# A change to a kernel

A Trainium2 kernel in raw Bass. Each change is traced through the code before it is run; then its result is given, and at the end why.

## The inputs

From the reference program:

~~~python
kernel_name = 'mk_xattn_seq_d2_seqx_r4_d5dc71'
~~~

The reference program's inputs, by name, type and shape:

~~~text
x: float32 [8, 512, 256]
ctx_1024: float32 [8, 512, 256]
L0_xattn_ln1_g: float32 [256]
L0_xattn_ln1_b: float32 [256]
L0_xattn_ln2_g: float32 [256]
L0_xattn_ln2_b: float32 [256]
L0_xattn_ln3_g: float32 [256]
L0_xattn_ln3_b: float32 [256]
L0_xattn_a1_wq: float32 [256, 256]
L0_xattn_a1_wk: float32 [256, 256]
L0_xattn_a1_wv: float32 [256, 256]
L0_xattn_a1_wo: float32 [256, 256]
L0_xattn_a1_bo: float32 [256]
L0_xattn_a2_wq: float32 [256, 256]
L0_xattn_a2_wk: float32 [256, 256]
L0_xattn_a2_wv: float32 [256, 256]
L0_xattn_a2_wo: float32 [256, 256]
L0_xattn_a2_bo: float32 [256]
L0_xattn_ff_w1: float32 [256, 2048]
L0_xattn_ff_b1: float32 [2048]
L0_xattn_ff_w2: float32 [1024, 256]
L0_xattn_ff_b2: float32 [256]
L0_xattn_d_q1: float32 [1]
L0_xattn_d_k1: float32 [1]
L0_xattn_d_v1: float32 [1]
L0_xattn_d_w1: float32 [1]
L0_xattn_d_q2: float32 [1]
L0_xattn_d_k2: float32 [1]
L0_xattn_d_v2: float32 [1]
L0_xattn_d_w2: float32 [1]
L1_xattn_sa_wq: float32 [256, 256]
L1_xattn_sa_bq: float32 [256]
L1_xattn_sa_wk: float32 [256, 256]
L1_xattn_sa_bk: float32 [256]
L1_xattn_sa_wv: float32 [256, 256]
L1_xattn_sa_bv: float32 [256]
L1_xattn_sa_wo: float32 [256, 256]
L1_xattn_sa_bo: float32 [256]
L1_xattn_ca_wq: float32 [256, 256]
L1_xattn_ca_bq: float32 [256]
L1_xattn_ca_wk: float32 [256, 256]
L1_xattn_ca_bk: float32 [256]
L1_xattn_ca_wv: float32 [256, 256]
L1_xattn_ca_bv: float32 [256]
L1_xattn_ca_wo: float32 [256, 256]
L1_xattn_ca_bo: float32 [256]
L1_xattn_ln1_g: float32 [256]
L1_xattn_ln1_b: float32 [256]
L1_xattn_ln2_g: float32 [256]
L1_xattn_ln2_b: float32 [256]
L1_xattn_ln3_g: float32 [256]
L1_xattn_ln3_b: float32 [256]
L1_xattn_router_w: float32 [256, 8]
L1_xattn_router_b: float32 [8]
L1_xattn_e_w1: float32 [8, 256, 1024]
L1_xattn_e_b1: float32 [8, 1024]
L1_xattn_e_w2: float32 [8, 1024, 256]
L1_xattn_e_b2: float32 [8, 256]
~~~

## The kernel

This version passes the check below. Parts that the changes do not touch are left out, as marked.

~~~python
import collections
from contextlib import ExitStack
import concourse.bass as bass
from concourse import mybir
ALU = mybir.AluOpType
ACT = mybir.ActivationFunctionType
AX = mybir.AxisListType
F32 = mybir.dt.float32
BF16 = mybir.dt.bfloat16
F16 = mybir.dt.float16
U32 = mybir.dt.uint32
I32 = mybir.dt.int32
P = 128
NBATCH, N, D, H = 8, 512, 256, 16
DH = D // H
KT = D // P
NT = N // P
HG = 4
NG = H // HG
SLOT = P // HG
FF = 4 * D
FT = FF // P
NE = 8
NTILES = NBATCH * NT
# ... lines 25 to 27 left out
WSLOTS = 4
# ... lines 29 to 35 left out
Q_PART = [0, 0, 1, 0, 2, 1]
K_PART = [0, 1, 0, 2, 0, 1]
PAIR_ROWS = DH * len(Q_PART)
SHIFT_ROWS = 3
UNITS = NG * NT * 2
# ... lines 41 to 46 left out
MEANS = {
    "S": "scores_filled", "M": "rowmax_found", "nb": "exp_bias_ready", "E": "probs_ready", "R": "rowsum_inverted",
    "Q": "probs_quantised", "T": "transposes_filled", "ev": "probs_t_ready", "AV": "quantised_sums_filled",
    "do": "quantised_out_drained", "A": "max_scores_filled", "am": "max_taken", "ms": "max_split", "MT": "max_turned",
    "mt": "max_rows_ready", "B": "shifted_scores_filled", "E2": "exp_ready", "AV2": "exact_sums_filled",
    "n1": "sums_turned_and_inverted", "n2": "sums_scaled", "n3": "exact_out_ready", "xT": "x_turned", "dT": "xT_ready",
    "cT": "ctx_turned", "dc": "cT_ready", "k": "k_filled", "dk": "k_drained", "q": "q_filled", "dq": "q_drained",
    "v": "v_filled", "dv": "v_rounded", "dV": "v_exact_ready", "y": "projection_filled", "dy": "residual_added",
    "g": "gate_filled", "dg": "gate_drained", "ge": "gelu_ready", "w": "value_filled", "dw": "product_ready",
# ... lines 56 to 60 left out
ON = {"PE": "S T AV A MT B AV2 xT cT k q v y g w z",
      "DVE": "M nb R ev am n1 n3 st dy dz ki qi vi dV dw",
      "ACT": "E do mt E2 dT dc dk dq dv dg ge",
      "POOL": "Q ms n2 rs xn gb bi spk spq",
# ... lines 65 to 92 stand in the diff
def due(kind, B, s):
    if kind in ("y", "dy"):
# ... lines 95 to 101 left out
        for which, m in line:
# ... lines 103 to 137 left out
def program_steps():
    room, part_line = rooms()
    steps = {}
    def step(kind, B, s, n, *behind):
        steps[(kind, B, s, n)] = [b for b in behind if b] + ([(kind, B, s, n - 1)] if n else [])
    def xn_left(kind, B, s):
        if (kind, B, s) not in room["xn"]:
# ... lines 145 to 148 left out
        if (B, s) not in room[name]:
# ... lines 150 to 155 left out
        which = name[0]
# ... lines 157 to 177 left out
    def project(B, s, which):
        a, stage = ("dc" if s in (1, 4) and which != "q" else "dT"), quant_before(B, s) if s < 2 else exact_before(B, s)
# ... lines 180 to 189 left out
        for m in range(KT):
# ... lines 191 to 201 left out
            if s >= 3:
                for i in range(3):
                    step("sp" + which, B, s, 3 * m + i, ("d" + which, B, s, m), i and ("sp" + which, B, s, 3 * m + i - 1))
                step("ps" + which, B, s, m, ("sp" + which, B, s, 3 * m + 2), stage and ("pk" + which, *stage, m))
                step("pk" + which, B, s, m, ("ps" + which, B, s, m), stage and ("B", *stage, 16 * m + 15))
        if s < 2:
# ... lines 208 to 218 stand in the diff
        return line[at - 1][1:] if at else None
    def exact_before(B, s):
# ... lines 221 to 226 left out
        return line[at - 1][1:] if at else None
    def quantised(B, s):
# ... lines 229 to 241 stand in the diff
                step("E", B, s, 2 * u + h, ("nb", B, s, u), 2 * u + h and ("E", B, s, 2 * u + h - 1), u >= 2 and ("Q", B, s, 2 * u - 4 + h))
# ... lines 243 to 257 stand in the diff
        same = lambda kind, n: ahead and ((kind, *ahead, n) if ahead[1] >= 3 else None)
        for n in range(NT * NG * HG):
            g = n // 16
            step("A", B, s, n, *([("pkk", B, s, n // 32), ("pkq", B, s, n // 32)] if n % 32 == 0 else []),
                 ("A", B, s, n - 1) if n else None, ("am", B, s, n - 2) if n >= 2 else tail("E", 2 * UNITS - 1))
            step("am", B, s, n, ("A", B, s, n), n % 16 == 0 and g >= 2 and ("ms", B, s, g - 2))
        for g in range(NG):
            step("ms", B, s, g, ("am", B, s, 16 * g + 15))
            step("MT", B, s, g, ("ms", B, s, g))
            step("mt", B, s, g, ("MT", B, s, g), g >= 2 and ("mr", B, s, g - 2))
# ... lines 268 to 283 stand in the diff
        turn(B, 0, [("xn", B, 0, 1)])
        for which in "kqv":
# ... lines 286 to 312 left out
        for which in "kqv":
# ... lines 314 to 324 left out
        norm(B, 5)
        step("ST", B, 5, 0, ("gb", B, 5, 1))
# ... lines 327 to 335 stand in the diff
    return (DRAINED_BY[kind], B, s, n // pieces_of(kind, s))
def program_order():
# ... lines 338 to 346 left out
    for e in steps:
        if not left[e]:
            waiting[ENGINE[e[0]]].append(e)
    free = dict.fromkeys(ON, 0.0)
# ... lines 351 to 355 left out
        kind, B, s, n = e
        best = None
        for bank in (7, 6):
# ... lines 359 to 367 left out
        kind, B, s, n = e
# ... lines 369 to 371 left out
    while len(order) < len(steps):
# ... lines 373 to 390 left out
        kind, B, s, n = e
        if kind in SERIAL_JOBS and n % pieces_of(kind, s) == 0:
            bank = bank_for(e)[0]
            held[bank] = e
            bank_of[e] = bank
        if kind in ("S", "A") and n == 0:
# ... lines 397 to 404 left out
        free[engine] = t + takes(*e)
        ended[e] = free[engine] + (LANDS[kind] if kind in LANDS else 0.0)
        order.append(e)
        for f in followers[e]:
            left[f] -= 1
            ready[f] = max(ready[f], ended[e] + (HOP if ENGINE[f[0]] != engine else 0.0))
            if not left[f]:
                waiting[ENGINE[f[0]]].append(f)
    return order, bank_of
def bank_table(order, bank_of):
    held, banks, waits_for = {}, {}, {}
# ... lines 416 to 426 stand in the diff
            mine = (5,)
        elif kind == "AV2" and i % NT == 0:
            mine = (6,)
        elif e in bank_of:
            mine = (bank_of[e],)
        else:
            continue
        waits_for[e] = [held[bank] if bank in held else None for bank in mine]
        for bank in mine:
# ... lines 436 to 440 left out
    for n, (kind, B, s, i) in enumerate(order):
        if kind in ("k", "q", "v"):
# ... lines 443 to 445 left out
        elif kind in ("g", "w"):
# ... lines 447 to 459 left out
def transformer(nc, scratch, x, ctx, w, mid, rows_in):
    ORDER, SERIAL_BANK = program_order()
    AT = {e: n for n, e in enumerate(ORDER)}
    NO, count = {}, collections.Counter()
    for e in ORDER:
        NO[e] = count[e[0]]
# ... lines 466 to 481 left out
    Q_STAGES = [(B, s) for kind, B, s, n in ORDER if kind == "S" and n == 0]
    X_STAGES = [(B, s) for kind, B, s, n in ORDER if kind == "A" and n == 0]
# ... lines 484 to 486 left out
    with ExitStack() as es:
        def sb(name, shape, dt):
            return es.enter_context(nc.sbuf_tensor(name, shape, dt))
# ... lines 490 to 496 stand in the diff
        cols = {n: sb("col_" + n, [P, KT], F32) for n in col_names}
        ffb1 = sb("ffb1", [P, 2 * FT], F32)
        step_in = sb("step_in", [P, 8], F32)
# ... lines 500 to 511 left out
        xn = sb("xn", [P, NT, D], F32)
        xT = sb("xT", [P, KT, N], F32)
        cT = sb("cT", [P, KT, N], F32)
# ... lines 515 to 521 left out
        qi = sb("qi", [P, KT, N], BF16)
# ... lines 523 to 525 left out
        kst = sb("kst", [P, H, N], BF16)
# ... lines 527 to 529 left out
        pq = sb("pq", [P, 2, 2, N], F16)
        big = sb("big", [P, 2 * HG * NT * N], BF16)
        probs_t = big[:, :].rearrange("p (b h j i) -> p b h j i", b=2, h=HG, j=NT)
# ... lines 533 to 540 stand in the diff
        rsum = sb("rsum", [P, 2, 2], F32)
        rinv = sb("rinv", [P, 2, 2], F32)
        rstep = sb("rstep", [P, 2, 2], F32)
        m32 = sb("m32", [P, 2, NT, HG], F32)
        m_res = sb("m_res", [P, 2, NT, HG], F32)
        mparts = sb("mparts", [P, 2, NT, HG, SHIFT_ROWS], BF16)
        mT = sb("mT", [HG * SHIFT_ROWS, 2, N], BF16)
# ... lines 548 to 556 stand in the diff
        s_ring = [sem(f"weight_piece_loaded{i}") for i in range(RING)]
        s_stored = sem("batch_stored")
# ... lines 559 to 563 left out
        SIG = {kind: sem(name) for kind, name in MEANS.items()}
        here = [0]
        def value_of(kind, B, s, n=0, part=None):
            per = PER[kind] if kind in PER else 1
            return per * NO[(kind, B, s, n)] + (per if part is None else part)
        def after(eng, kind, B, s, n=0, part=None):
            assert AT[(kind, B, s, n)] <= here[0], (ORDER[here[0]], kind, B, s, n)
            eng.wait_ge(SIG[kind], value_of(kind, B, s, n, part))
        def after_ordinal(eng, kind, n, part=None):
            if n >= 0:
                per = PER[kind] if kind in PER else 1
                eng.wait_ge(SIG[kind], per * n + (per if part is None else part))
        def bank_free(eng, e):
            seen = []
            for held in HELD[e]:
# ... lines 579 to 588 left out
                else:
                    after(eng, *drain_of(*held))
# ... lines 591 to 606 left out
        def piece(eng, B, s, kind, n):
            i = PIECE_OF[(B, s, kind, n)]
            eng.wait_ge(s_ring[i % RING], 16 * (i // RING) + 16)
            return wring[:, i % RING, :, :]
        def bank(e):
            kind, B, s, n = e
            return ps[:, BANKS[(kind, B, s, n - n % pieces_of(kind, s))][0], :]
        def causal(s):
# ... lines 615 to 624 stand in the diff
            def load_piece(i):
                B, s, kind, n = PIECE_KEYS[i]
# ... lines 627 to 632 left out
                elif kind in "gw":
                    c = (FF if kind == "g" else 0) + n * D
                    src = w["ff_w1"][:, c:c + D].rearrange("(k p) n -> p k n", p=P)
# ... lines 636 to 668 stand in the diff
            for at, e in enumerate(ORDER):
                here[0] = at
# ... lines 671 to 676 left out
                if kind == "LC":
                    xn_free(sp, e)
                    sp.dma_start(xn[:, :, :], ctx[B].rearrange("(t p) d -> p t d", p=P)).then_inc(s_c, 16)
                if kind in ("psk", "psq"):
# ... lines 681 to 683 left out
                    stage = before(X_STAGES, B, s)
                    if stage:
# ... lines 686 to 691 stand in the diff
                    sp.wait_ge(s_parts[slot % 2], 16 * (slot // 2) + 16)
                    stage = before(X_STAGES, B, s)
                    if stage:
# ... lines 695 to 700 left out
                if kind == "mr":
                    g = n
                    after(sp, "mt", B, s, g)
                    for h in range(HG):
                        sp.dma_start(qst[PAIR_ROWS:PAIR_ROWS + SHIFT_ROWS, HG * g + h, :],
                                     mT[SHIFT_ROWS * h:SHIFT_ROWS * (h + 1), g % 2, :]).then_inc(s_shift[g % 2], 16)
                if kind == "ST":
# ... lines 708 to 717 stand in the diff
            nc.gpsimd.memset(head_row[:, :], 1.0).then_inc(s_set, 1)
            nc.gpsimd.memset(eps[:, :], EPS).then_inc(s_set, 1)
# ... lines 720 to 728 stand in the diff
                                    base=0, pattern=[[-1, P]], channel_multiplier=1).then_inc(s_set, 1)
            nc.gpsimd.affine_select(out=hide_future_t[:, :], in_=hide_future_t[:, :], compare_op=ALU.is_ge, fill=MASKED,
                                    base=0, pattern=[[1, P]], channel_multiplier=-1).then_inc(s_set, 1)
# ... lines 732 to 742 stand in the diff
                if kind == "rs":
                    after(pool, "st", B, s, 1)
                    nc.gpsimd.tensor_tensor(ve[:, s, :], mv[:, s, :, 1], eps[:, :], ALU.add).then_inc(SIG["rs"], 1)
                    nc.gpsimd.tensor_scalar(minus_mean[:, s, :], mv[:, s, :, 0], -1.0, 0.0, ALU.mult, ALU.add).then_inc(SIG["rs"], 1)
                    pool.wait_ge(SIG["rs"], value_of("rs", B, s, 0, 1))
                    nc.gpsimd.tensor_tensor(rstd[:, s, :], ve[:, s, :], minus_half[:, :], ALU.pow).then_inc(SIG["rs"], 1)
                if kind == "xn":
# ... lines 750 to 752 left out
                    for t in (2 * n, 2 * n + 1):
                        src = X[:, B % 3, t, :]
# ... lines 755 to 760 stand in the diff
                if kind == "gb":
                    gain, bias = ("l1_ln1_g", "l1_ln1_b") if s == 4 else ("l1_ln2_g", "l1_ln2_b")
                    after(pool, "xn", B, s, n)
                    nc.gpsimd.tensor_tensor(two, two, row(gain), ALU.mult).then_inc(SIG["gb"], 1)
                    after(pool, "gb", B, s, n, 1)
                    nc.gpsimd.tensor_tensor(two, two, row(bias), ALU.add).then_inc(SIG["gb"], 1)
                if kind == "bi":
# ... lines 768 to 771 left out
                    nc.gpsimd.tensor_tensor(two, two, row(BIAS_ROW[s]), ALU.add).then_inc(SIG["bi"], 1)
                if kind == "Q":
                    u, h, i = n // 2, n % 2, NO[e] // 2
                    if h == 0:
                        after(pool, "R", B, s, u)
                        after_ordinal(pool, "Q", NO[e] - 3)
                        nc.gpsimd.tensor_tensor(rstep[:, u % 2, :], rinv[:, u % 2, :],
                                                inv_step[:, 4 * s + 3:4 * s + 4].broadcast_to([P, 2]), ALU.mult).then_inc(s_steps, 1)
                        pool.wait_ge(s_steps, i + 1)
                        after_ordinal(pool, "T", i - 2)
                    nc.gpsimd.tensor_scalar(pq[:, u % 2, h, :], probs[:, u % 2, h, :], rstep[:, u % 2, h:h + 1],
                                            HALF_ROUND, ALU.mult, ALU.add).then_inc(SIG["Q"], 1)
# ... lines 784 to 796 left out
                if kind == "ms":
# ... lines 798 to 801 left out
                    nc.gpsimd.tensor_copy(dst[:, :, :, 0], src).then_inc(SIG["ms"], 1)
                    pool.wait_ge(SIG["ms"], value_of("ms", B, s, g, 1))
                    nc.gpsimd.tensor_tensor(res, src, dst[:, :, :, 0], ALU.subtract).then_inc(SIG["ms"], 1)
                    pool.wait_ge(SIG["ms"], value_of("ms", B, s, g, 2))
                    nc.gpsimd.tensor_copy(dst[:, :, :, 1], res).then_inc(SIG["ms"], 1)
                    pool.wait_ge(SIG["ms"], value_of("ms", B, s, g, 3))
# ... lines 808 to 830 stand in the diff
                here[0] = at
                kind, B, s, n = e
                if kind == "st":
# ... lines 834 to 839 left out
                    for i in range(2):
                        nc.vector.bn_stats(bn6[:, s, 2 * n + i, :], X[:, B % 3, 2 * n + i, :]).then_inc(SIG["st"], 1)
                    for i in range(2):
                        after(dve, "st", B, s, n, i + 1)
                        nc.vector.bn_aggr(mv[:, s, 2 * n + i, :], bn6[:, s, 2 * n + i, :]).then_inc(SIG["st"], 1)
                if kind in ("dy", "dz"):
# ... lines 846 to 849 left out
                    nc.vector.tensor_tensor(two, bank(src), two, ALU.add).then_inc(SIG[kind], 1)
                if kind == "ki":
                    if n == 0:
                        after(dve, "dk", B, s, KT - 1)
                        stage = before(Q_STAGES, B, s)
                        if stage:
                            after(dve, "S", *stage, 2 * UNITS - 1)
                        nc.vector.tensor_scalar(kmask[:, 0, :, :], kf[:, :, :], -ROUND, QMAX, ALU.add, ALU.min).then_inc(SIG["ki"], 1)
# ... lines 858 to 862 left out
                if kind == "qi":
                    if n == 0:
                        after(dve, "dq", B, s, KT - 1)
                        stage = before(Q_STAGES, B, s)
                        if stage:
                            after(dve, "S", *stage, 2 * UNITS - 1)
                        nc.vector.tensor_scalar(qi[:, :, :], qf[:, :, :], -ROUND, QMAX, ALU.add, ALU.min).then_inc(SIG["qi"], 1)
                    else:
                        after(dve, "qi", B, s, 0)
                        nc.vector.tensor_scalar(qi[:, :, :], qi[:, :, :], QMIN, None, ALU.max).then_inc(SIG["qi"], 1)
                if kind == "vi":
                    if n == 0:
                        after(dve, "dv", B, s, 1)
                        nc.vector.tensor_scalar(xn[:, :, :], xn[:, :, :], -ROUND, QMAX, ALU.add, ALU.min).then_inc(SIG["vi"], 1)
                    else:
                        after(dve, "vi", B, s, 0)
                        stage = before(Q_STAGES, B, s)
# ... lines 880 to 882 left out
                        nc.vector.tensor_scalar(
                            v_int[:, :, :].rearrange("p t (i b d) -> p t i b d", b=2, d=SLOT)[:, :, :, p, DH * p:DH * (p + 1)],
                            xn[:, :, :].rearrange("p t (i b d) -> p t i b d", b=2, d=DH)[:, :, :, p, :], QMIN, None, ALU.max)\
                            .then_inc(SIG["vi"], 1)
                if kind == "dV":
                    src = ("v", B, s, 2 * n + 1)
                    after(dve, *src)
# ... lines 890 to 895 stand in the diff
                        bank(src).rearrange("p (t h d) -> p t h d", t=2, h=H),
                        row[:, :].rearrange("p (h d) -> p h d", h=H).unsqueeze(1).broadcast_to([P, 2, H, DH]), ALU.add)\
                        .then_inc(SIG["dV"], 1)
                if kind == "dw":
# ... lines 900 to 905 stand in the diff
                    after(dve, "S", B, s, 2 * n + 1)
                    a = BANKS[("S", B, s, 2 * n)][0]
                    nc.vector.tensor_reduce(nmax[:, n % 2, :], ps[:, a:a + 2, :], AX.X, ALU.max, negate=True).then_inc(SIG["M"], 1)
                if kind == "nb":
                    after(dve, "M", B, s, n)
                    nc.vector.tensor_scalar(nbias[:, n % 2, :], nmax[:, n % 2, :], sc[:, s:s + 1], None, ALU.mult).then_inc(SIG["nb"], 1)
                if kind == "R":
                    after(dve, "E", B, s, 2 * n + 1)
                    nc.vector.reciprocal(rinv[:, n % 2, :], rsum[:, n % 2, :]).then_inc(SIG["R"], 1)
                if kind == "ev":
# ... lines 916 to 919 left out
                    nc.vector.tensor_scalar(probs_t[:, g % 2, 2 * p:2 * p + 2, :, t * P:(t + 1) * P], PT,
                                            -HALF_ROUND, WMAX, ALU.add, ALU.min).then_inc(SIG["ev"], 1)
                if kind == "am":
                    after(dve, "A", B, s, n)
                    g, t, h = n // 16, n // HG % NT, n % HG
                    if n % 16 == 0:
                        after_ordinal(dve, "ms", n // 16 + NG * X_STAGES.index((B, s)) - 2)
                    width = (t + 1) * P if causal(s) else N
                    nc.vector.tensor_reduce(m32[:, g % 2, t, h:h + 1], bank(("A", B, s, n))[:, 0:width],
# ... lines 929 to 948 stand in the diff
                if kind == "dT":
                    src = ("xT", B, s, n)
                    after(act, *src)
                    if n == 0 and e in XT_BEFORE:
# ... lines 953 to 958 stand in the diff
                if kind == "dc":
                    src = ("cT", B, s, n)
# ... lines 961 to 964 left out
                    nc.scalar.activation(cT[:, n, :], bank(src), ACT.Identity).then_inc(SIG["dc"], 1)
                if kind in ("dk", "dq"):
# ... lines 967 to 970 left out
                    first = (kind, B, s, 0)
# ... lines 972 to 982 left out
                    else:
# ... lines 984 to 988 left out
                        nc.scalar.activation(parts[:, slot % 2, 0, :], bank(src), ACT.Identity, bias=bias).then_inc(SIG[kind], 1)
                if kind == "dv":
# ... lines 991 to 994 left out
                    nc.scalar.activation(xn[:, 2 * n:2 * n + 2, :].rearrange("p t d -> p (t d)"), bank(src), ACT.Copy,
                                         scale=inv_step[:, 4 * s + 2:4 * s + 3], bias=ROUND).then_inc(SIG["dv"], 1)
                if kind == "dg":
# ... lines 998 to 1001 left out
                    nc.scalar.activation(uT[:, n, :], bank(src), ACT.Identity, bias=ffb1[:, FT + n:FT + n + 1]).then_inc(SIG["dg"], 1)
                if kind == "ge":
                    after(act, "dg", B, 2, FT - 1)
                    for i in range(2):
                        part = uT[:, FT // 2 * i:FT // 2 * (i + 1), :]
                        nc.scalar.activation(part, part, ACT.Gelu).then_inc(SIG["ge"], 1)
                if kind == "do":
                    m = n
# ... lines 1010 to 1016 stand in the diff
                    if h == 0:
                        after(act, "nb", B, s, u)
                    after_ordinal(act, "Q", NO[e] - 4)
                    nc.scalar.activation(probs[:, u % 2, h, :], ps[:, BANKS[("S", B, s, n)][0], :], ACT.Exp,
                                         bias=nbias[:, u % 2, h:h + 1], scale=sc[:, s:s + 1],
                                         accum_out=rsum[:, u % 2, h:h + 1]).then_inc(SIG["E"], 1)
                if kind == "mt":
                    after(act, "MT", B, s, n)
                    i = NG * X_STAGES.index((B, s)) + n
                    if i >= 2:
                        act.wait_ge(s_shift[n % 2], 16 * HG * (i // 2))
                    nc.scalar.activation(mT[:, n % 2, :], bank(("MT", B, s, n)).bitcast(BF16)[0:HG * SHIFT_ROWS, 0:N],
                                         ACT.Copy).then_inc(SIG["mt"], 1)
                if kind == "E2":
# ... lines 1031 to 1039 left out
                    else:
                        last = nc.scalar.activation(ex[:, p, h, :, :], ps[:, a:b + 1, :], ACT.Exp, scale=SCALE)
                    last.then_inc(SIG["E2"], 1)
# ... lines 1043 to 1049 stand in the diff
                if kind in ("xT", "cT"):
                    if n == 0:
                        if kind == "cT":
                            pe.wait_ge(s_c, 16 * (NO[("LC", B, s, 0)] + 1))
# ... lines 1054 to 1064 left out
                if kind in ("k", "q", "v"):
                    from_ctx = s in (1, 4) and kind != "q"
                    src = cT if from_ctx else xT
                    wt = piece(pe, B, s, kind, 0)
# ... lines 1069 to 1076 left out
                    else:
                        m, k = n // KT, n % KT
# ... lines 1079 to 1099 stand in the diff
                    wt = piece(pe, B, 2, kind, f // 2)
                    if n == 0 and kind == "g":
                        after(pe, "dT", B, 2, KT - 1)
# ... lines 1103 to 1107 left out
                if kind == "z":
                    t, i = n // 4, n % 4
                    wt = piece(pe, B, 2, "z", i)
# ... lines 1111 to 1199 left out
def experts(nc, mid, rows_in, rows_out, w, out):
    with ExitStack() as es:
        def sb(name, shape, dt):
            return es.enter_context(nc.sbuf_tensor(name, shape, dt))
        def sem(name):
            return es.enter_context(nc.semaphore(name))
        xs = sb("moe_x", [P, NTILES, D], F32)
        acc = sb("acc", [P, NTILES, D], F32)
        xT = sb("moe_xT", [P, 2, KT, N], F32)
# ... lines 1209 to 1218 left out
        before = sb("before", [P, P], BF16)
# ... lines 1220 to 1235 left out
        wt = sb("wt", [P, 2, NTILES], F32)
# ... lines 1237 to 1244 left out
        first = sb("first", [P, NE], F32)
# ... lines 1246 to 1267 left out
        s_set = sem("moe_set")
# ... lines 1269 to 1281 left out
        s_w = [sem(f"expert_loaded{i}") for i in range(WSLOTS)]
# ... lines 1283 to 1657 left out
~~~

## The check

Each version is built for the chip and then run in the instruction-level simulator with its race detector on. The run must end, and the outputs must be finite and agree with the reference within bounds. A version can fail by a data race, a semaphore race, a deadlock, NaN or inf, wrong values, a read of memory that it has not written, or a refusal by the build. The simulator fills memory that was never written with NaN and refuses most reads of bytes that still belong to an earlier tile.

## Change 1, to the kernel above

~~~diff
--- before.py
+++ after.py
@@ -65,28 +65,34 @@
       "SP": "LX LC psk psq pkk pkq mr ST"}
 ENGINE = {kind: engine for engine, kinds in ON.items() for kind in kinds.split()}
 LANDS = {"LX": 2.5, "LC": 2.5, "psk": 2.2, "psq": 2.2, "pkk": 3.2, "pkq": 3.2, "mr": 2.4, "ST": 2.5}
-TAKES = {"S": 0.23, "M": 1.22, "nb": 0.21, "E": 0.98, "R": 0.17, "Q": 0.72, "T": 0.5, "ev": 0.69, "AV": 0.26, "do": 0.75,
-         "ms": 1.2, "MT": 0.3, "mt": 0.6, "mr": 0.25, "n1": 0.85, "n2": 1.1, "n3": 0.62,
-         "xT": 0.46, "dT": 0.77, "cT": 0.46, "dc": 0.66, "k": 0.86, "q": 0.86, "v": 0.86, "dv": 0.7, "dV": 0.7,
-         "ki": 0.8, "qi": 0.8, "vi": 0.9, "spk": 1.2, "spq": 1.2, "psk": 0.1, "psq": 0.1, "pkk": 0.5, "pkq": 0.5,
-         "dy": 0.7, "g": 0.86, "dg": 0.7, "ge": 8.0, "w": 0.86, "dw": 0.76, "z": 0.86, "dz": 0.7,
-         "bi": 1.2, "gb": 2.4, "ST": 0.1, "LX": 0.1, "LC": 0.1, "st": 1.25, "rs": 1.2, "xn": 1.15}
+TAKES = {"S": 0.33, "M": 1.22, "nb": 0.23, "E": 0.98, "R": 0.17, "Q": 0.72, "T": 0.7, "ev": 0.69, "AV": 0.4, "do": 0.69,
+         "ms": 1.2, "MT": 0.42, "mt": 0.6, "mr": 0.25, "n1": 1.0, "n2": 0.6, "n3": 0.71,
+         "xT": 0.75, "dT": 0.77, "cT": 0.45, "dc": 0.66, "k": 0.98, "q": 0.98, "v": 0.97, "dv": 0.7, "dV": 0.7,
+         "ki": 0.63, "qi": 0.55, "vi": 0.53, "spk": 0.97, "spq": 0.97, "psk": 0.1, "psq": 0.1, "pkk": 0.5, "pkq": 0.5,
+         "dy": 0.7, "g": 0.98, "dg": 0.7, "ge": 3.75, "w": 1.0, "dw": 0.76, "z": 1.0, "dz": 0.7,
+         "bi": 1.2, "gb": 2.6, "ST": 0.1, "LX": 0.1, "LC": 0.1, "st": 0.96, "rs": 1.36, "xn": 1.09}
 HOP = 0.08
+LONE = 4
+def s_pair(B, u):
+    lone = LONE if B else 0
+    return 0 if u < lone else (u - lone + (1 if lone else 0)) % 2
+def b_pair(n):
+    return 2 if n >= UNITS - 8 or n % 2 == 0 else 4
 def takes(kind, B, s, n):
     if kind == "y":
-        return 0.86
+        return 0.98
     if kind in ("dk", "dq"):
-        return 0.7 if s < 2 else 1.35
+        return 0.69 if s < 2 else 1.26
     if kind == "A":
-        return 0.24 if s == 4 else 0.1 + 0.055 * (n // HG % NT + 1)
+        return 0.31 if s == 4 else 0.13 + 0.062 * (n // HG % NT + 1)
     if kind == "am":
         return 0.69 if s == 4 else 0.16 + 0.132 * (n // HG % NT + 1)
     if kind == "B":
-        return 0.45 if s == 4 else (0.5, 0.3)[n // 4 % 2]
+        return 0.51 if s == 4 else (0.64, 0.44)[n // 4 % 2]
     if kind == "E2":
         return 1.04 if s == 4 else (1.12, 0.7)[n // 4 % 2]
     if kind == "AV2":
-        return 0.88 if s == 4 else 0.22 * (NT - n % NT)
+        return 0.94 if s == 4 else 0.3 * (NT - n % NT)
     return TAKES[kind]
 def section_of(s, B):
     return {0: 4 * B, 3: 4 * B + 5, 1: 4 * B + 2, 4: 4 * B + 7}[s]
@@ -208,11 +214,10 @@
             for n in range(3 if which == "k" else 2):
                 step(which + "i", B, s, n, ("d" + which, B, s, KT - 1), stage and ("S", *stage, 2 * UNITS - 1), n and (which + "i", B, s, n - 1))
     def output(B, s):
-        depth = KT if s < 2 else NG
-        for n in range(NT * depth // 2):
-            step("y", B, s, n, ("do", B, s, 1) if s < 2 else ("n3", B, s, NG - 1), n and ("y", B, s, n - 1))
+        for n in range(NT):
+            step("y", B, s, n, ("do", B, s, 1) if s < 2 else ("n3", B, s, KT - 1), n and ("y", B, s, n - 1))
         for n in range(2):
-            step("dy", B, s, n, ("y", B, s, (n + 1) * depth - 1), ("bi", B, s, n))
+            step("dy", B, s, n, ("y", B, s, (n + 1) * KT - 1), ("bi", B, s, n))
     def quant_before(B, s):
         line = sorted((section_of(z, b), b, z) for b in range(NBATCH) for z in (0, 1))
         at = line.index((section_of(s, B), B, s))
@@ -229,13 +234,17 @@
         ahead, last = other_kind_before(B, s), quant_before(B, s)
         tail = lambda kind, n: ahead and ((kind, *ahead, n) if ahead[1] >= 3 else None)
         for u in range(UNITS):
-            first = [("ki", B, s, 2), ("qi", B, s, 1), tail("am", NT * NG * HG - 1)] if u == 0 else [("S", B, s, 2 * u - 1)]
-            if u == 1:
-                first.append(tail("E2", UNITS - 1))
-            if u < 2 and ahead and ahead[1] < 3:
-                first.append(("E", *ahead, 2 * UNITS - 1))
+            mine = [v for v in range(u) if s_pair(B, v) == s_pair(B, u)]
             for h in range(2):
-                step("S", B, s, 2 * u + h, *first, h and ("S", B, s, 2 * u), u >= 2 and ("E", B, s, 2 * u - 4 + h))
+                if mine:
+                    free = ("E", B, s, 2 * mine[-1] + h)
+                elif ahead and ahead[1] < 3:
+                    free = ("E", *ahead, 2 * UNITS - 1)
+                elif s_pair(B, u) == 0:
+                    free = tail("am", NT * NG * HG - 2 + h)
+                else:
+                    free = tail("E2", UNITS - 1)
+                step("S", B, s, 2 * u + h, *((("ki", B, s, 2), ("qi", B, s, 1)) if u == 0 else ()), free)
             step("M", B, s, u, ("S", B, s, 2 * u + 1), u and ("M", B, s, u - 1))
             step("nb", B, s, u, ("M", B, s, u), u and ("nb", B, s, u - 1))
             for h in range(2):
@@ -243,15 +252,15 @@
             step("R", B, s, u, ("E", B, s, 2 * u + 1), u and ("R", B, s, u - 1))
             for h in range(2):
                 step("Q", B, s, 2 * u + h, ("R", B, s, u), 2 * u + h and ("Q", B, s, 2 * u + h - 1), u >= 2 and ("T", B, s, u - 2))
-            step("T", B, s, u, ("Q", B, s, 2 * u + 1), u >= 1 and ("ev", B, s, u - 1), u == 0 and tail("E2", UNITS - 1))
-            free = u % 8 == 0 and (("AV", B, s, NT * (u // 8 - 2) + NT - 1) if u >= 16 else tail("AV2", NT * NG - 1))
+            step("T", B, s, u, ("Q", B, s, 2 * u + 1), u >= 1 and ("ev", B, s, u - 1), u == 0 and tail("E2", UNITS - 9))
+            free = u % 8 == 0 and (("AV", B, s, NT * (u // 8 - 2) + NT - 1) if u >= 16 else tail("AV2", NT * NG - 3 + u // 4))
             step("ev", B, s, u, ("T", B, s, u), u and ("ev", B, s, u - 1), free or None)
         for n in range(NT * NG):
             g, j = n // NT, n % NT
             step("AV", B, s, n, ("ev", B, s, 8 * g + 7), ("vi", B, s, 2), n and ("AV", B, s, n - 1),
-                 n == 8 and ("do", B, s, 0), n == 0 and tail("E2", UNITS - 1))
+                 n == 8 and ("do", B, s, 0), n == 0 and tail("E2", UNITS - 9))
         for m in range(KT):
-            step("do", B, s, m, ("AV", B, s, 8 * m + 7), m == 0 and last and ("y", *last, 2 * NT // 2 * KT // 2 - 1))
+            step("do", B, s, m, ("AV", B, s, 8 * m + 7), m == 0 and last and ("y", *last, NT - 1))
     def exact(B, s):
         ahead, last = other_kind_before(B, s), exact_before(B, s)
         tail = lambda kind, n: ahead and ((kind, *ahead, n) if ahead[1] < 3 else None)
@@ -268,16 +277,17 @@
             step("mr", B, s, g, ("mt", B, s, g))
             for h in range(8):
                 n = 8 * g + h
-                step("B", B, s, n, ("mr", B, s, g), ("B", B, s, n - 1) if n else None,
-                     ("E2", B, s, n - 2) if n >= 2 else tail("do", 1) or same("E2", UNITS - 1))
+                mine = [v for v in range(n) if b_pair(v) == b_pair(n)]
+                step("B", B, s, n, ("mr", B, s, g), ("E2", B, s, mine[-1]) if mine else tail("do", 1) or same("E2", UNITS - 1))
                 step("E2", B, s, n, ("B", B, s, n), g and h % 4 == 0 and ("AV2", B, s, NT * (g - 1) + 2 * (h // 4) + 1))
             for j in range(NT):
                 n = NT * g + j
                 step("AV2", B, s, n, ("E2", B, s, 8 * g + 4 * (j // 2) + 3), ("dV", B, s, 1), n and ("AV2", B, s, n - 1),
                      j == 0 and g and ("n1", B, s, g - 1))
-            step("n1", B, s, g, ("AV2", B, s, NT * g + NT - 1), g >= 2 and ("n3", B, s, g - 2))
+            step("n1", B, s, g, ("AV2", B, s, NT * g + NT - 1), g >= 2 and ("n2", B, s, g - 2))
             step("n2", B, s, g, ("n1", B, s, g))
-            step("n3", B, s, g, ("n2", B, s, g), g == 0 and last and ("y", *last, NT * NG // 2 - 1))
+            if g % 2:
+                step("n3", B, s, g // 2, ("n2", B, s, g), g == 1 and last and ("y", *last, NT - 1))
     for B in range(NBATCH):
         step("LX", B, 0, 0, ("ST", B - 3, 5, 0) if B >= 3 else None)
         norm(B, 0)
@@ -327,9 +337,7 @@
     return steps
 SERIAL_JOBS = ("xT", "cT", "k", "q", "v", "y", "g", "w", "z", "MT")
 def pieces_of(kind, s):
-    if kind == "y":
-        return KT if s < 2 else NG
-    return {"k": KT, "q": KT, "v": 2, "g": KT, "w": KT, "z": 2 * NT}[kind] if kind in "kqvgwz" else 1
+    return {"y": KT, "k": KT, "q": KT, "v": 2, "g": KT, "w": KT, "z": 2 * NT}[kind] if kind in "kqvgwyz" else 1
 def drain_of(kind, B, s, n):
     if kind == "v":
         return ("dv" if s < 2 else "dV", B, s, n // 2)
@@ -416,11 +424,11 @@
     for e in order:
         kind, B, s, i = e
         if kind == "S":
-            mine = (i % 4,)
+            mine = (2 * s_pair(B, i // 2) + i % 2,)
         elif kind == "A":
             mine = (i % 2,)
         elif kind == "B":
-            mine = [(2, 3), (4, 5)][i % 2]
+            mine = (b_pair(i), b_pair(i) + 1)
         elif kind == "T":
             mine = (4,)
         elif kind == "AV" and i % (2 * NT) == 0:
@@ -490,7 +498,8 @@
         def sem(name):
             return es.enter_context(nc.semaphore(name))
         wring = sb("wring", [P, RING, 2, D], F32)
-        wo = {s: sb(f"wo_{s}", [P, NG, D], F32) for s in (3, 4)}
+        wo = {s: sb(f"wo_{s}", [P, KT, D], F32) for s in (3, 4)}
+        zero = sb("zero", [P, D], F32)
         rows = {n: sb("row_" + n, [P, D], F32) for n in
                 ("a1_bo", "a2_bo", "ff_b2", "sa_bv", "sa_bo", "ca_bv", "ca_bo", "l1_ln1_g", "l1_ln1_b", "l1_ln2_g", "l1_ln2_b")}
         col_names = ("ln1_g", "ln1_b", "ln2_g", "ln2_b", "ln3_g", "ln3_b", "sa_bq", "sa_bk", "ca_bq", "ca_bk")
@@ -533,8 +542,9 @@
         ex = big[:, :].bitcast(F32).rearrange("p (b h j i) -> p b h j i", b=2, h=HG, j=2)
         uT = sb("uT", [P, FT, N], F32)
         oTq = sb("oTq", [P, KT, N], F32)
-        oTx = sb("oTx", [P, NG, N], F32)
+        oTx = sb("oTx", [P, KT, N], F32)
         otr = sb("otr", [P, 2, N // SLOT, SLOT], F32)
+        opack = sb("opack", [P, 2, N // SLOT, SLOT], F32)
         sums = sb("sums", [P, 2, N // SLOT], F32)
         nmax = sb("nmax", [P, 2, 2], F32)
         nbias = sb("nbias", [P, 2, 2], F32)
@@ -548,9 +558,11 @@
         ps = es.enter_context(nc.psum_tensor("ps", [P, 8, N], F32))
         PT = ps[:, 4, :].bitcast(F16).rearrange("p (h j i) -> p h j i", h=2, j=NT)
         OUTQ, OUTX = ps[:, 5, :], ps[:, 6, :]
-        s_w = sem("weights_loaded")
+        s_w = sem("steps_and_first_gain_loaded")
+        s_ones = sem("shift_rows_of_k_set")
+        s_rows = sem("rows_loaded")
+        s_rest = sem("all_constants_loaded")
         s_zeroed = sem("rows_zeroed")
-        s_wo = sem("last_projection_loaded")
         s_set = sem("constants_set")
         s_x = [sem(f"x_loaded{i}") for i in range(3)]
         s_c = sem("ctx_loaded")
@@ -615,10 +627,21 @@
             return s == 3
         def lo(s, jt):
             return jt * P if causal(s) else 0
-        NLOAD = HG + len(rows) + len(col_names) * KT + 1 + 8
-        CONSTS = 22
+        FIRST_COLS = ("ln1_g", "ln1_b")
+        NFIRST = 8 + len(FIRST_COLS) * KT
+        NREST = (len(col_names) - len(FIRST_COLS)) * KT + 1 + 2 * 2 * HG
+        CONSTS = 20
         ROWS_PER = BLOCKS * BLOCK // P
         FILLS = range(0, ROWS_PER, NG)
+        told = set()
+        def rows_loaded(eng):
+            if (eng, "rows") not in told:
+                told.add((eng, "rows"))
+                eng.wait_ge(s_rows, 16 * len(rows))
+        def rest_loaded(eng):
+            if (eng, "rest") not in told:
+                told.add((eng, "rest"))
+                eng.wait_ge(s_rest, 16 * NREST)
         block = es.enter_context(nc.Block())
         @block.sync
         def _(sp):
@@ -636,33 +659,35 @@
                 else:
                     src = w["ff_w2"][2 * n * P:2 * (n + 1) * P, :].rearrange("(f p) n -> p f n", p=P)
                 sp.dma_start(wring[:, i % RING, :, :], src).then_inc(s_ring[i % RING], 16)
-            def load_wo(s, n, loaded):
-                src = w[n].rearrange("(g h d) n -> h d g n", g=NG, h=HG)
+            def load_wo(s, n):
+                src = w[n].rearrange("(g p h d) n -> h p d g n", g=KT, p=2, h=HG)
                 for h in range(HG):
-                    sp.dma_start(wo[s][SLOT * h:SLOT * h + DH, :, :], src[h]).then_inc(loaded, 16)
+                    for p in range(2):
+                        r0 = SLOT * h + DH * p
+                        sp.dma_start(wo[s][r0:r0 + DH, :, :], src[h, p]).then_inc(s_rest, 16)
             def load_x(B):
                 if B >= 3:
                     sp.wait_ge(s_stored, 16 * (B - 2))
                 sp.dma_start(X[:, B % 3, :, :], x[B].rearrange("(t p) d -> p t d", p=P)).then_inc(s_x[B % 3], 16)
             load_x(0)
-            for i, n in enumerate(("d_q1", "d_k1", "d_v1", "d_w1", "d_q2", "d_k2", "d_v2", "d_w2")):
-                sp.dma_start(step_in[:, i:i + 1], w[n].rearrange("(a n) -> a n", a=1).broadcast_to([P, 1])).then_inc(s_w, 16)
-            for n in col_names:
-                for k in range(KT):
-                    sp.dma_start(cols[n][:, k:k + 1], w[n][k * P:(k + 1) * P].rearrange("(p a) -> p a", a=1)).then_inc(s_w, 16)
             for i in range(RING):
                 load_piece(i)
             for n, t in rows.items():
-                sp.dma_start(t[:, :], w[n].rearrange("(a n) -> a n", a=1).broadcast_to([P, D])).then_inc(s_w, 16)
-            sp.dma_start(ffb1[:, :], w["ff_b1"].rearrange("(f p) -> p f", p=P), allow_slow_non_contiguous=True).then_inc(s_w, 16)
-            sp.wait_ge(s_set, 2)
-            load_wo(3, "sa_wo", s_w)
+                sp.dma_start(t[:, :], w[n].rearrange("(a n) -> a n", a=1).broadcast_to([P, D])).then_inc(s_rows, 16)
+            for n in col_names:
+                if n not in FIRST_COLS:
+                    for k in range(KT):
+                        sp.dma_start(cols[n][:, k:k + 1], w[n][k * P:(k + 1) * P].rearrange("(p a) -> p a", a=1)).then_inc(s_rest, 16)
+            sp.dma_start(ffb1[:, :], w["ff_b1"].rearrange("(f p) -> p f", p=P), allow_slow_non_contiguous=True).then_inc(s_rest, 16)
+            load_wo(3, "sa_wo")
+            load_wo(4, "ca_wo")
             to = rows_in.rearrange("b r d -> (b r) d").rearrange("(p n) d -> p n d", p=P)
-            for i in FILLS:
-                n = min(NG, ROWS_PER - i)
-                sp.dma_start(to[:, i:i + n, :], wo[4][:, 0:n, :]).then_inc(s_zeroed, 16)
-            sp.wait_ge(s_zeroed, 16 * len(FILLS))
-            load_wo(4, "ca_wo", s_wo)
+            unfilled = list(FILLS)
+            def fill_some_rows():
+                if unfilled:
+                    i = unfilled.pop(0)
+                    n = min(NG, ROWS_PER - i)
+                    sp.dma_start(to[:, i:i + n, :], zero[:, :].unsqueeze(1).broadcast_to([P, n, D])).then_inc(s_zeroed, 16)
             freed = {}
             for i in range(RING, len(PIECES)):
                 freed.setdefault(AT[PIECES[i - RING][1]], []).append(i)
@@ -686,6 +711,7 @@
                         sp.wait_ge(s_stack[(which, n)], 96 * (X_STAGES.index(stage) + 1))
                     sp.dma_start(scratch["qk".index(which)][:, n * P:(n + 1) * P, :].rearrange("c p n -> p c n"), parts[:, slot % 2, :, :])\
                         .then_inc(s_parts[slot % 2], 16)
+                    fill_some_rows()
                 if kind in ("pkk", "pkq"):
                     which = kind[2]
                     slot = PARTS_NO[("d" + which, B, s, n)]
@@ -708,10 +734,10 @@
                     after(sp, "gb", B, 5, 1)
                     sp.dma_start(mid[B].rearrange("(t p) d -> p t d", p=P), X[:, B % 3, :, :]).then_inc(s_stored, 16)
             sp.wait_ge(s_stored, 16 * NBATCH)
+            sp.wait_ge(s_zeroed, 16 * len(FILLS))
         @block.gpsimd
         def _(pool):
-            for s in (3, 4):
-                nc.gpsimd.memset(wo[s][:, :, :], 0.0).then_inc(s_set, 1)
+            nc.gpsimd.memset(zero[:, :], 0.0).then_inc(s_set, 1)
             nc.gpsimd.memset(id32[:, :], 0.0).then_inc(s_set, 1)
             nc.gpsimd.memset(hide_future[:, :], 0.0).then_inc(s_set, 1)
             nc.gpsimd.memset(hide_future_t[:, :], 0.0).then_inc(s_set, 1)
@@ -720,9 +746,7 @@
             nc.gpsimd.memset(minus_half[:, :], -0.5).then_inc(s_set, 1)
             nc.gpsimd.memset(v_int[:, :, :], 0.0).then_inc(s_set, 1)
             nc.gpsimd.memset(v_f32[:, :, :], 0.0).then_inc(s_set, 1)
-            pool.wait_ge(s_set, 10)
-            nc.gpsimd.memset(kst[PAIR_ROWS:PAIR_ROWS + SHIFT_ROWS, :, :], 1.0).then_inc(s_set, 1)
-            pool.wait_ge(s_set, 11)
+            pool.wait_ge(s_set, 9)
             nc.gpsimd.affine_select(out=id32[:, :], in_=id32[:, :], compare_op=ALU.not_equal, fill=1.0,
                                     base=0, pattern=[[-1, P]], channel_multiplier=1).then_inc(s_set, 1)
             nc.gpsimd.affine_select(out=hide_future[:, :], in_=hide_future[:, :], compare_op=ALU.is_ge, fill=MASKED,
@@ -732,11 +756,10 @@
             nc.gpsimd.memset(v_f32[:, :, :].rearrange("p t (h d) -> p t h d", h=H)[:, :, :, DH:DH + 1], 1.0).then_inc(s_set, 1)
             nc.gpsimd.affine_select(out=head_row[:, :], in_=head_row[:, :], compare_op=ALU.is_ge, fill=0.0,
                                     base=0, pattern=[[-DH, 8]], channel_multiplier=1).then_inc(s_set, 1)
-            pool.wait_ge(s_set, 16)
+            pool.wait_ge(s_set, 14)
             nc.gpsimd.affine_select(out=head_row[:, :], in_=head_row[:, :], compare_op=ALU.is_ge, fill=0.0,
                                     base=DH - 1, pattern=[[DH, 8]], channel_multiplier=-1).then_inc(s_set, 1)
             pool.wait_ge(s_set, CONSTS)
-            pool.wait_ge(s_w, 16 * NLOAD)
             for at, e in enumerate(ORDER):
                 here[0] = at
                 kind, B, s, n = e
@@ -755,6 +778,7 @@
                         nc.gpsimd.tensor_scalar(xn[:, t, :] if s < 3 else src, src, minus_mean[:, s, t:t + 1], rstd[:, s, t:t + 1],
                                                 ALU.add, ALU.mult).then_inc(SIG["xn"], 1)
                 if kind in ("gb", "bi"):
+                    rows_loaded(pool)
                     two = X[:, B % 3, 2 * n:2 * n + 2, :]
                     def row(name):
                         return rows[name][:, :].unsqueeze(1).broadcast_to([P, 2, D])
@@ -808,23 +832,25 @@
                     nc.gpsimd.tensor_tensor(dst[:, :, :, 2], res, dst[:, :, :, 1], ALU.subtract).then_inc(SIG["ms"], 1)
                 if kind == "n2":
                     after(pool, "n1", B, s, n)
-                    o = otr[:, n % 2, :, :]
-                    nc.gpsimd.tensor_tensor(o, o, sums[:, n % 2, :].unsqueeze(2).broadcast_to([P, N // SLOT, SLOT]), ALU.mult)\
+                    after_ordinal(pool, "n3", NO[e] // 2 - 2)
+                    nc.gpsimd.tensor_tensor(opack[:, n // 2 % 2, :, DH * (n % 2):DH * (n % 2 + 1)], otr[:, n % 2, :, 0:DH],
+                                            sums[:, n % 2, :].unsqueeze(2).broadcast_to([P, N // SLOT, DH]), ALU.mult)\
                         .then_inc(SIG["n2"], 1)
         @block.vector
         def _(dve):
-            dve.wait_ge(s_set, 17)
+            nc.vector.memset(kst[PAIR_ROWS:PAIR_ROWS + SHIFT_ROWS, :, :], 1.0).then_inc(s_ones, 1)
+            dve.wait_ge(s_set, 15)
             nc.vector.tensor_copy(id16[:, :], id32[:, :])
             nc.vector.tensor_copy(idb[:, :], id32[:, :])
             for p in range(2):
                 last = nc.vector.tensor_reduce(parity[:, p:p + 1], head_row[:, p::2], AX.X, ALU.add)
             last.then_inc(s_set, 1)
-            dve.wait_ge(s_w, 16 * NLOAD)
+            dve.wait_ge(s_w, 16 * NFIRST)
             nc.vector.reciprocal(inv_step[:, :], step_in[:, :])
             steps = step_in[:, :].rearrange("p (a n) -> p a n", a=2)
             nc.vector.tensor_tensor(sc[:, 0:2], steps[:, :, 0], steps[:, :, 1], ALU.mult).then_inc(s_set, 1)
             nc.vector.tensor_tensor(sc[:, 2:4], steps[:, :, 2], steps[:, :, 3], ALU.mult).then_inc(s_set, 1)
-            dve.wait_ge(s_set, 20)
+            dve.wait_ge(s_set, 18)
             nc.vector.tensor_scalar(sc[:, 0:2], sc[:, 0:2], SCALE, None, ALU.mult).then_inc(s_set, 2)
             dve.wait_ge(s_set, CONSTS)
             for at, e in enumerate(ORDER):
@@ -890,6 +916,7 @@
                     stage = before(X_STAGES, B, s)
                     if stage and n == 0:
                         after(dve, "AV2", *stage, NT * NG - 1)
+                    rows_loaded(dve)
                     row = rows["sa_bv" if s == 3 else "ca_bv"]
                     nc.vector.tensor_tensor(
                         v_f32[:, 2 * n:2 * n + 2, :].rearrange("p t (h d) -> p t h d", h=H)[:, :, :, 0:DH],
@@ -900,6 +927,7 @@
                     src = ("w", B, 2, KT * n + KT - 1)
                     after(dve, *src)
                     after(dve, "ge", B, 2, 0, n // (FT // 2) + 1)
+                    rest_loaded(dve)
                     nc.vector.scalar_tensor_tensor(out=uT[:, n, :], in0=bank(src), scalar=ffb1[:, n:n + 1],
                                                    in1=uT[:, n, :], op0=ALU.add, op1=ALU.mult).then_inc(SIG["dw"], 1)
                 if kind == "M":
@@ -929,20 +957,25 @@
                                             AX.X, ALU.max, negate=True).then_inc(SIG["am"], 1)
                 if kind == "n1":
                     after(dve, "AV2", B, s, NT * n + NT - 1)
-                    after_ordinal(dve, "n3", NO[e] - 2)
+                    after_ordinal(dve, "n2", NO[e] - 2)
                     nc.vector.transpose(otr[:, n % 2, :, :].rearrange("p b d -> p (b d)"), OUTX).then_inc(SIG["n1"], 1)
                     dve.wait_ge(SIG["n1"], value_of("n1", B, s, n, 1))
                     nc.vector.reciprocal(sums[:, n % 2, :], otr[:, n % 2, :, DH]).then_inc(SIG["n1"], 1)
                 if kind == "n3":
-                    after(dve, "n2", B, s, n)
+                    after(dve, "n2", B, s, 2 * n + 1)
                     stage = before(X_STAGES, B, s)
                     if stage and n == 0:
-                        after(dve, "y", *stage, NT * NG // 2 - 1)
-                    nc.vector.transpose(oTx[:, n, :], otr[:, n % 2, :, :].rearrange("p b d -> p (b d)")).then_inc(SIG["n3"], 1)
+                        after(dve, "y", *stage, NT - 1)
+                    nc.vector.transpose(oTx[:, n, :], opack[:, n % 2, :, :].rearrange("p b d -> p (b d)")).then_inc(SIG["n3"], 1)
         @block.scalar
         def _(act):
+            for i, n in enumerate(("d_q1", "d_k1", "d_v1", "d_w1", "d_q2", "d_k2", "d_v2", "d_w2")):
+                act.dma_start(step_in[:, i:i + 1], w[n].rearrange("(a n) -> a n", a=1).broadcast_to([P, 1])).then_inc(s_w, 16)
+            for n in FIRST_COLS:
+                for k in range(KT):
+                    act.dma_start(cols[n][:, k:k + 1], w[n][k * P:(k + 1) * P].rearrange("(p a) -> p a", a=1)).then_inc(s_w, 16)
             act.wait_ge(s_set, CONSTS)
-            act.wait_ge(s_w, 16 * NLOAD)
+            act.wait_ge(s_w, 16 * NFIRST)
             for at, e in enumerate(ORDER):
                 here[0] = at
                 kind, B, s, n = e
@@ -953,6 +986,8 @@
                         _, B0, s0, _ = XT_BEFORE[e]
                         after(act, XT_DONE[s0][0], B0, s0, XT_DONE[s0][1])
                     kw = {}
+                    if s > 0:
+                        rest_loaded(act)
                     if s < 3:
                         kw = dict(scale=cols[f"ln{s + 1}_g"][:, n:n + 1], bias=cols[f"ln{s + 1}_b"][:, n:n + 1])
                     nc.scalar.activation(xT[:, n, :], bank(src), ACT.Identity, **kw).then_inc(SIG["dT"], 1)
@@ -1010,7 +1045,7 @@
                     after(act, "AV", B, s, 2 * NT * m + 2 * NT - 1)
                     stage = before(Q_STAGES, B, s)
                     if stage and m == 0:
-                        after(act, "y", *stage, NT * KT // 2 - 1)
+                        after(act, "y", *stage, NT - 1)
                     nc.scalar.activation(oTq[:, m, :], OUTQ, ACT.Identity, scale=sc[:, 2 + s:3 + s]).then_inc(SIG["do"], 1)
                 if kind == "E":
                     u, h = n // 2, n % 2
@@ -1043,7 +1078,7 @@
         @block.tensor
         def _(pe):
             pe.wait_ge(s_set, CONSTS)
-            pe.wait_ge(s_w, 16 * NLOAD)
+            pe.wait_ge(s_ones, 1)
             for at, e in enumerate(ORDER):
                 here[0] = at
                 kind, B, s, n = e
@@ -1079,21 +1114,18 @@
                         last = nc.tensor.matmul(bank(e), wt[:, k, m * P:(m + 1) * P], src[:, k, :], start=(k == 0), stop=(k == KT - 1))
                     last.then_inc(SIG[kind], 1)
                 if kind == "y":
-                    depth = pieces_of("y", s)
                     if n == 0:
                         if s < 2:
                             after(pe, "do", B, s, 1)
                         else:
-                            after(pe, "n3", B, s, NG - 1)
-                            if s == 4:
-                                pe.wait_ge(s_wo, 16 * HG)
+                            after(pe, "n3", B, s, KT - 1)
+                            rest_loaded(pe)
                     wt, src = (piece(pe, B, s, "y", 0), oTq) if s < 2 else (wo[s], oTx)
-                    if n % depth == 0:
+                    if n % KT == 0:
                         bank_free(pe, e)
-                    for i in range(2 * n, 2 * n + 2):
-                        t, k = i // depth, i % depth
-                        last = nc.tensor.matmul(bank(e)[:, t % 2 * D:(t % 2 + 1) * D], src[:, k, t * P:(t + 1) * P], wt[:, k, :],
-                                                start=(k == 0), stop=(k == depth - 1))
+                    for k in range(KT):
+                        last = nc.tensor.matmul(bank(e)[:, n % 2 * D:(n % 2 + 1) * D], src[:, k, n * P:(n + 1) * P], wt[:, k, :],
+                                                start=(k == 0), stop=(k == KT - 1))
                     last.then_inc(SIG["y"], 1)
                 if kind in ("g", "w"):
                     f, k = n // KT, n % KT
~~~

### Trace

1. The hunks in order.
   - Cost table, `LONE`, `s_pair`, `b_pair`: host scheduling, and PSUM banks of S and B.
   - `output`: y becomes NT steps per stage, with `n3` ending at KT-1.
   - `quantised`: S, T, ev and AV dependencies.
   - `exact`: B pairs, n1 behind n2, n3 once per two groups.
   - `pieces_of` and `bank_table`: y has KT pieces, and new S and B banks.
   - SBUF: `wo` and `oTx` halved; `zero` and `opack` added.
   - Semaphores `s_ones`, `s_rows`, `s_rest` added and `s_wo` dropped.
   - Load counts, `CONSTS` 20, `rows_loaded`, `rest_loaded`.
   - SP: `load_wo` and `fill_some_rows`.
   - Pool: memsets, and n2 into `opack`.
   - DVE: `kst` ones, n1 and n3 waits.
   - ACT: first loads and `rest_loaded`. PE: `s_ones`, y loop.

2. Constants on `s_set`. Pool now issues `zero` plus eight memsets (id32, two masks, head_row, eps, minus_half, v_int, v_f32), which is 9 and matches `wait_ge(s_set, 9)`. Three affine_selects, the v_f32 ones and the first head_row select give 14, matching the next wait. The last select gives 15, where DVE waits. Parity adds 1 (16), two products reach 18, the waited value, and +2 gives 20 = `CONSTS`. DVE adds nothing before 15, so no wait can be met by another engine's increment. The count closes.

3. Load counts. ACT issues 8 + 2·2 = 12 = `NFIRST`. `s_rest` receives 8·2 columns, 1 for ffb1 and 8 + 8 for wo, which is 33; `NREST` = 16 + 1 + 16 = 33. `s_rows` gets `len(rows)`. Every wait takes the full total; the Trainium skill's DMA page warns that with DMAs in flight sharing a semaphore a smaller count can pass before one of them has landed.

4. Does some reader miss its new wait? `step_in` is read by DVE after `s_w`; pool and ACT see inv_step and sc after `s_set` 20. ln1 columns at dT s=0 are in the first 12. Other columns on ACT follow a dT with `s > 0`, which calls `rest_loaded(act)`: dk and dq of s=3 follow dT of s=3. dk of s=4 comes from ctx, but its cT load must take xn in room order, behind earlier sections; that room code is left out. dg follows dT s=2. dw calls `rest_loaded(dve)`, gb and bi `rows_loaded(pool)`, dV `rows_loaded(dve)`, and PE y of s≥3 `rest_loaded(pe)`. Each printed reader has a wait of its own or one earlier on its queue.

5. `kst[96:99]` ones: DVE writes with `s_ones`, PE waits 1 before any event. The pair rows end at 16·6 = 96, so pkk rows are disjoint by size. Start partition 96 with three rows is a legal quadrant start.

6. `wo` is no longer zeroed. Are all rows loaded? r0 = 32h + 16p covers 0, 16, 32, …, 112, each 16 rows, so all 128 partitions are written over both g. The source head is 8g + 4p + h. On the other side, n2 for group n writes `opack[n//2 % 2]`, columns 16(n%2) to +16. OUTX row 32h+c transposes to column c of a block, and n3 transposes back to row 32h + 16(n%2) + c, of head 4n+h = 8(n//2)+4(n%2)+h. The layouts agree. Both halves of all 32 columns are filled before n3, so no NaN enters.

7. `opack` and `otr` reuse. n3 waits n2 of 2n+1, an ordinal that includes 2n. n2 waits n3 ordinal `NO[e]//2 - 2`: at the third stage's first group NO=8, this asks for n3 ordinal 2, the second stage's first, same slot 0. For NO=2, -1 means no wait and slot 1 is fresh. NO=4 asks ordinal 0. n1 overwrites otr and sums once n2 `NO-2` has read both; n3 no longer reads otr. Can the n3 wait lock? The asked-for n3 belongs to the previous stage, needing only its own n2 and an older y; no printed chain holds it behind the new n2.

8. y counts. For s<2 the old events were NT·KT/2 = 4, each with t=n, k=0,1; the new loop is identical. For s≥3 there are now 4 events; events 0 and 1 share one bank in halves 0:256 and 256:512. Event 0 finishes both k before event 1 sets start, so clearing bits costs nothing. dy n sits behind y 2n+1, and `NT - 1` = 3 is the last y in every printed wait. The dy source lines are left out.

9. S banks. For B=0, pairs alternate. For B>0, units 0..3 use banks 0,1, unit 4 uses 2,3, unit 5 uses 0,1, ending unit 31 on 0,1. M reads `a:a+2` with a in {0,2}. S(4) has no earlier unit in its pair: does nb(4) overwrite nbias slot 0 under E(2)? S(3) waits E(2) through its bank, S(4) follows on PE (the Trainium skill gives MATMULs program order), and M(4) waits S(4). Slot 0 is free. S(5) waits E(3) likewise. rsum is held by E's wait on Q `NO-4`, which follows R.

10. B banks. n=0..23 alternate 2,3 and 4,5; n=24..31 use only 2,3. The last user of banks 4,5 is B 23, drained by E2 23 = `UNITS - 9`, precisely what T(0) and AV(0) now ask. B 24 waits E2 22 and B 25 waits E2 24. S(4) waits E2 31; S(0) h waits am 62+h on bank h. `held` follows the same tables, so order and waits coincide.

11. `big` is shared by probs_t and ex, 16 KiB per half. ev units 0..7 write half 0, last read by AV2 with g=3, j=1, index 13 = NT·NG-3. ev 8 writes half 1, asking 13+2 = 15, the last. The ordering steps are right. The ev wait lines are left out; should they still ask AV2 15 through `after`, its assert could trip. Nothing printed shows that.

12. Zero fill. Does SP read `zero` before its memset? The fill is called under psk or psq, which steps place after pool's sp event, and pool passed `s_set` 20 first; the `after` line itself is left out. There are 8·2·2·2 = 64 calls; the number of fills depends on BLOCKS, left out, and would have to exceed 64 to hang the final wait, meaning over 256 rows per partition against 32 tokens per partition. Only the end of the block waits for them, before the experts run.

13. Space: wo -4 KiB, oTx -4, opack +4, zero +1, so use falls by 3 KiB.

14. Weighing: counts, layouts and bank handovers all close. The riskiest new access is ev writing half 0 of `big` after AV2 13 only; the step `tail("AV2", NT * NG - 3 + u // 4)` matches the true last reader, with the engine-side wait unseen. A build assert there is the leftover doubt. The forecast is a pass.

Verdict before the run: it passes the check (chance of passing: 77 in 100).

### Result

The version passed the check. It also gave the right result on a Trainium2 chip.

## Why change 1 passed

A near version failed with a semaphore race:

~~~text
SemaphoreRace: Pool (I-1617) waits for semaphore $104 constants_set >= 9, which can be met by Pool (I-1605) (incremented it to 1), Pool (I-1606) (incremented it to 2), DVE (I-7109) (incremented it to 3), Pool (I-1607) (incremented it to 4), Pool (I-1608) (incremented it to 5), Pool (I-1609) (incremented it to 6), Pool (I-1610) (incremented it to 7), Pool (I-1611) (incremented it to 8), Pool (I-1612) (incremented it to 9) and also by Pool (I-1605) (incremented it to 1), Pool (I-1606) (incremented it to 2), Pool (I-1607) (incremented it to 4), Pool (I-1608) (incremented it to 5), Pool (I-1609) (incremented it to 6), Pool (I-1610) (incremented it to 7), Pool (I-1611) (incremented it to 8), Pool [cut]
~~~

From that version to this one:

~~~diff
--- before.py
+++ after.py
@@ -560,4 +560,5 @@
         OUTQ, OUTX = ps[:, 5, :], ps[:, 6, :]
         s_w = sem("steps_and_first_gain_loaded")
+        s_ones = sem("shift_rows_of_k_set")
         s_rows = sem("rows_loaded")
         s_rest = sem("all_constants_loaded")
@@ -630,5 +631,5 @@
         NFIRST = 8 + len(FIRST_COLS) * KT
         NREST = (len(col_names) - len(FIRST_COLS)) * KT + 1 + 2 * 2 * HG
-        CONSTS = 21
+        CONSTS = 20
         ROWS_PER = BLOCKS * BLOCK // P
         FILLS = range(0, ROWS_PER, NG)
@@ -838,6 +839,6 @@
         @block.vector
         def _(dve):
-            nc.vector.memset(kst[PAIR_ROWS:PAIR_ROWS + SHIFT_ROWS, :, :], 1.0).then_inc(s_set, 1)
-            dve.wait_ge(s_set, 16)
+            nc.vector.memset(kst[PAIR_ROWS:PAIR_ROWS + SHIFT_ROWS, :, :], 1.0).then_inc(s_ones, 1)
+            dve.wait_ge(s_set, 15)
             nc.vector.tensor_copy(id16[:, :], id32[:, :])
             nc.vector.tensor_copy(idb[:, :], id32[:, :])
@@ -850,5 +851,5 @@
             nc.vector.tensor_tensor(sc[:, 0:2], steps[:, :, 0], steps[:, :, 1], ALU.mult).then_inc(s_set, 1)
             nc.vector.tensor_tensor(sc[:, 2:4], steps[:, :, 2], steps[:, :, 3], ALU.mult).then_inc(s_set, 1)
-            dve.wait_ge(s_set, 19)
+            dve.wait_ge(s_set, 18)
             nc.vector.tensor_scalar(sc[:, 0:2], sc[:, 0:2], SCALE, None, ALU.mult).then_inc(s_set, 2)
             dve.wait_ge(s_set, CONSTS)
@@ -1078,4 +1079,5 @@
         def _(pe):
             pe.wait_ge(s_set, CONSTS)
+            pe.wait_ge(s_ones, 1)
             for at, e in enumerate(ORDER):
                 here[0] = at
~~~

The most fragile place is start-up counting on `s_set`. Pool issues nine memsets, the last of them `v_f32`, then passes `pool.wait_ge(s_set, 9)`. DVE's new memset of the `kst` shift rows runs beside them with nothing ordering it. This version sends it to its own semaphore, `.then_inc(s_ones, 1)`, and PE takes `pe.wait_ge(s_ones, 1)` before its first event.

In the near version the same memset incremented `s_set`. Its message shows DVE (I-7109) bringing the count to 3 and Pool I-1605 to I-1612, eight instructions, supplying the rest of 9. The wait could therefore pass with the ninth Pool memset (likely `v_f32`) unfinished, although the later `v_f32` ones write relies on it. The rule, from the message: a wait must not be satisfiable by different sets of increments.

Here only Pool increments up to 15. DVE adds 1 after waiting for 15, then 2, giving the waited 18, and then 2 more reach `CONSTS = 20`. Each threshold therefore needs every earlier increment.

The trace in hindsight. The forecast was right. Step 2 decided it, with "DVE adds nothing before 15", and step 5 added the PE wait on `s_ones`. The trace did not name the neighbouring fault as the danger and ranked the reuse of `big` as riskiest, yet its reasons close the real one. Recounted: 9, 14, 15, 16, 18 and 20 on `s_set`; 12 and 33 loads; last readers AV2 13 and 15; 64 fill calls; 3 KiB less space. Steps 4, 8, 11 and 12 leaned on left-out lines: room order, the dy source, the ev wait and the fill count. The pass settles that no assert or hang arose from them in this run.

To carry over. When a set-up write moves to another engine, check whether its increment can stand in for one of the old engine's in an intermediate wait on a shared semaphore. A separate semaphore also needs a wait on the engine that reads the data, unless what that engine already waits for, such as a later compute increment of the writing engine, covers the write.
